# A change to a kernel

A Trainium2 kernel in raw Bass. Each change is traced through the code before it is run; then its result is given, and at the end why.

## The inputs

The reference program's inputs, by name, type and shape:

~~~text
x: float32 [64, 64, 16, 16]
L0_conv_gamma1: float32 [64]
L0_conv_beta1: float32 [64]
L0_conv_w1: float32 [64, 64, 3, 3]
L0_conv_gamma2: float32 [64]
L0_conv_beta2: float32 [64]
L0_conv_w2: float32 [64, 64, 3, 3]
L0_conv_pat: int32 [3, 3]
L0_ffn_router_w: float32 [8, 64]
L0_ffn_w1: float32 [8, 682, 64]
L0_ffn_w2: float32 [8, 64, 682]
L0_ffn_w3: float32 [8, 682, 64]
~~~

## The kernel

This version passes the check below. Parts that the changes do not touch are left out, as marked.

~~~python
from contextlib import ExitStack
import concourse.bass as bass
from concourse import mybir
ALU = mybir.AluOpType
ACT = mybir.ActivationFunctionType
AX = mybir.AxisListType
F32 = mybir.dt.float32
F32R = mybir.dt.float32r
BF16 = mybir.dt.bfloat16
I32 = mybir.dt.int32
ROUND = 1.5 * 2.0 ** 23
LEVELS = 15.0
NOT_CHOSEN = -1e30
def conv_moe_kernel(nc, x, gamma1, beta1, w1, gamma2, beta2, w2, pat, router_w, ew1, ew2, ew3, out):
    N, C, H, W = x.shape
    E, HID, _ = ew1.shape
    HW = H * W
    HALF = N // 2
    S = 512
# ... lines 20 to 24 left out
    GP = 2 * GH
    TOK = N * HW
    TAPS = 9
    ROW = C + 2
    T = 512
    TH = T // 2
    REG = TOK + T
# ... lines 32 to 46 stand in the diff
    xv = x.rearrange("(h p i) c a b -> h p c i (a b)", h=2, i=2 * IMG)
    outv = out.rearrange("(h p i) c a b -> h p c i (a b)", h=2, i=2 * IMG)
    xs = nc.dram_tensor("expert_rows", [E * REG + TH, ROW], F32).ap()
    yout = nc.dram_tensor("result_rows", [2 * TOK, C], F32).ap()
    wsc = nc.dram_tensor("expert_w13", [E * 128, WST], F32).ap()
    w2sc = nc.dram_tensor("expert_w2", [E * 128, KT * C], F32).ap()
    with ExitStack() as ctx:
        def sb(name, shape, dt=F32):
            return ctx.enter_context(nc.sbuf_tensor(name, shape, dt))
        def sem(name):
            return ctx.enter_context(nc.semaphore(name))
        bank = [ctx.enter_context(nc.psum_tensor(f"bank{i}", [128, 512], F32)) for i in range(8)]
        ident = sb("ident", [128, 128])
# ... lines 60 to 63 left out
        before = sb("before", [128, 128], BF16)
# ... lines 65 to 112 left out
        mm = sb("route_pref", [128, GP])
# ... lines 114 to 119 left out
        gate = sb("gates", [128, 2, NS, GH])
        gsum = sb("gate_sum", [128, NS, GH])
        tm = sb("tile_map_work", [128, 8, LV, E])
        run = sb("tile_map_sums", [128, 2, 2 * LV * E])
        th = sb("half_map_work", [128, 6, E])
        tcol = sb("tile_map_col", [128, 5])
        twide = sb("tile_map_wide", [128, 2, 128])
# ... lines 127 to 141 stand in the diff
            n = 1
            for d in shape:
                n *= d
            v = cb[:, free[0]:free[0] + n]
            free[0] += n
            assert free[0] <= NS * S
            if len(shape) == 1:
                return v
            names = "abc"[:len(shape)]
# ... lines 151 to 165 stand in the diff
        gb_in = sem("gamma_beta_in")
        const_p = sem("const_pool")
        const_v = sem("const_vector")
        zero_p = sem("zeroed_pool")
        p_step = sem("pool_step")
        v_step = sem("vector_step")
        cen_rdy = sem("centred_ready")
# ... lines 173 to 197 left out
        qp_rdy = sem("quant_padded_ready")
        cv_rdy = sem("conv_ready")
        c1_rdy = sem("conv1_copied")
        x1_rdy = sem("x1_ready")
# ... lines 202 to 207 left out
        ch_rdy = sem("chosen_ready")
        pos_rdy = sem("positions_ready")
        slot_rdy = sem("slots_ready")
        scat = [sem(f"row_scatter{u}") for u in range(2)]
        rr_rdy = sem("router_rows_centred")
        rT2 = sem("router_turned")
        rwt_rdy = sem("router_T_ready")
# ... lines 215 to 221 stand in the diff
        ex_rdy = sem("exp_ready")
        ex_go = sem("exp_go")
        dummy_out = sem("dummy_out")
        map_rdy = sem("map_cols_ready")
        mapT_rdy = sem("map_turned")
        tmap_rdy = sem("tile_map_ready")
        ends_rdy = sem("region_ends_ready")
# ... lines 229 to 235 stand in the diff
        h3_rdy = sem("h3_ready")
        silu_rdy = sem("silu_ready")
        mul_rdy = sem("hidden_ready")
        w2_rdy = sem("w2_done")
        y_sb = sem("y_copied")
        ro_rdy = sem("rows_out_ready")
        yr_sb = sem("y_rows_ready")
# ... lines 243 to 252 left out
        def wait_apart(eng, sem_, value):
            eng.wait_ge(sem_, value)
            eng.sem_inc(passed, 1)
        def stripe(t, s):
            return t[:, bass.ds(s * S, S)]
        def pipelined(eng, front, back, n):
# ... lines 259 to 263 left out
            with eng.Fori(1, n // 2 - 1) as turn:
                i = 2 * turn
# ... lines 266 to 272 left out
        def pairs(eng, step):
            step(0, first=True)
            with eng.Fori(1, NP - 2) as p:
# ... lines 276 to 278 left out
        def tiles(eng, tile):
            for v in range(4):
                tile(v, v, (0, 0, 0), first=v == 0)
            with eng.Fori(1, NF // 4 - 1) as four:
                for v in range(4):
                    tile(4 * four + v, v, (0, 0, 0))
            tile(NF - 4, 0, (0, 0, 0))
            tile(NF - 3, 1, (0, 0, 0))
            tile(NF - 2, 2, (0, 0, 1))
            tile(NF - 1, 3, (0, 1, 1))
            with eng.Fori(NF // 4, NT // 4 - 1) as four:
                for v in range(4):
                    tile(4 * four + v, v, (1, 1, 1))
            tile(NT - 4, 0, (1, 1, 1))
            tile(NT - 3, 1, (1, 1, 1))
            tile(NT - 2, 2, (1, 1, 1), last=2)
            tile(NT - 1, 3, (1, 1, 1), last=1)
        conv_ps = [bank[0], bank[1]]
        w_bf = [bank[6 + k][:, 128:512].bitcast(BF16)[:, 0:TAPS * C] for k in range(2)]
        h1_ps, h3_ps, y_ps = bank[0:3], bank[3:6], bank[6]
        turn_ps = bank[7]
        def w_bank(b):
            return bank[6 + b % 2]
# ... lines 302 to 311 left out
        def _(sp):
            for p in range(NP):
# ... lines 314 to 318 left out
                if p == 1:
                    for k, w in enumerate((w1, w2)):
# ... lines 321 to 323 left out
            for k, v in enumerate((gamma1, beta1, gamma2, beta2)):
                for h in range(2):
                    sp.dma_start(gb[64 * h:64 * h + 64, k:k + 1],
                                 v.rearrange("(c a) -> c a", a=1)).then_inc(gb_in, 16)
            sp.wait_ge(const_v, 1)
            sp.dma_start(xs[DUMMY:DUMMY + TH, :].rearrange("(p g) c -> p g c", g=2),
                         pad_rows[:]).then_inc(dummy_out, 16)
            sp.wait_ge(w_zero, 1)
# ... lines 332 to 357 stand in the diff
            sp.wait_ge(w_out, 32 * E)
            def scattered(stripes):
# ... lines 360 to 366 stand in the diff
                    src = sp.value_load(at, min_val=0, max_val=DUMMY if two else DUMMY - T)
                    sp.dma_start(xrow[u][:, 2 * i:2 * i + n // 128, :],
                                 xs[bass.ds(src, n), :].rearrange("(p g) c -> p g c", g=n // 128)
                                 ).then_inc(xr_in[i][u], 16)
            def load_weights(j, u, two=0, first=False):
                for i in range(1 + two):
                    at = tmap[0:1, 2 + two, bass.ds(2 * j - 2 * NF + i if two else j, 1)]
# ... lines 374 to 380 stand in the diff
                                 ).then_inc(wt_in[i][u], 16)
            def pad(e):
                end = sp.value_load(ends[0:1, e:e + 1], min_val=0, max_val=DUMMY - TH)
                sp.dma_start(xs[bass.ds(end, TH), :].rearrange("(p g) c -> p g c", g=2), pad_rows[:]).then_inc(pad_out, 16)
            scattered(SNAPS[0])
            for u in range(2):
                load_rows(u, u)
                load_weights(u, u, first=True)
            for j in range(2, NF):
# ... lines 390 to 397 left out
            sp.wait_ge(tmap_rdy, 2)
            sp.wait_ge(pad_out, 16 * E)
            with sp.Fori(NF // 2, NT // 2) as pair_:
                j = 2 * pair_
                for u in range(2):
                    load_rows(j + u, u, two=1)
                    load_weights(j + u, u, two=1)
            for v in range(4):
                sp.wait_ge(y_out[v], 64 * (NT // 4))
# ... lines 407 to 418 left out
        def _(pool):
# ... lines 420 to 423 left out
            made(nc.gpsimd.memset(ident[:], 0.0))
            made(nc.gpsimd.affine_select(out=ident[:], in_=ident[:], compare_op=ALU.not_equal, fill=1.0,
                                         base=0, pattern=[[-1, 128]], channel_multiplier=1))
            made(nc.gpsimd.tensor_copy(ident_bf[:], ident[:]))
# ... lines 428 to 455 left out
            def scatter_row(i):
# ... lines 457 to 462 left out
                nc.gpsimd.indirect_dma_start(
                    xs, bass.IndirectOffsetOnAxis(ap=slot_all[:, s, k * GH + g:k * GH + g + 1], axis=0),
                    rows_all[:, s, g, :], None).then_inc(scat[u], 16)
            def scatter_y(j, v):
                wait_apart(pool, yr_sb, j + 3)
                if j >= 4:
                    wait_apart(pool, y_out[v], 64 * (j // 4))
                for g in range(4):
                    nc.gpsimd.indirect_dma_start(
                        yout, bass.IndirectOffsetOnAxis(ap=dest_all[:, j, g:g + 1], axis=0),
                        yrow[j % RING][:, g, :], None, bounds_check=2 * TOK - 1, oob_is_err=False
                    ).then_inc(y_out[v], 16)
            done = 0
            for j in range(NT):
                upto = min(int(ROWS_AHEAD + ROWS_PER_TILE * j), 2 * GH * NS)
# ... lines 478 to 481 left out
            assert done == 2 * GH * NS
# ... lines 483 to 488 left out
        def _(act):
# ... lines 490 to 494 left out
            def square(p):
                v = p % 2
                for u in range(2):
# ... lines 498 to 502 left out
                    nc.scalar.activation(stripe(yb, s), cen_ps[v][u][:], ACT.Copy).then_inc(y_cen, 1)
# ... lines 504 to 506 left out
            def levels(n):
                if n == 0:
                    act.wait_ge(wrec_rdy, 1)
                    for k in range(2):
                        ins = nc.scalar.activation(wc[:, k, :], wc[:, k, :], ACT.Copy, bias=0.5, scale=wrec[:, k:k + 1])
                elif n == 1:
                    act.wait_ge(wq_rdy, 1)
                    ins = nc.scalar.activation(wc[:], wc[:], ACT.Copy, bias=ROUND, scale=LEVELS)
                elif n == 2:
                    act.wait_ge(wq_rdy, 2)
                    ins = nc.scalar.activation(wc[:], wc[:], ACT.Copy, bias=-ROUND)
                elif n == 3:
                    act.wait_ge(wq_rdy, 3)
                    ins = nc.scalar.activation(wc[:], wc[:], ACT.Copy, bias=-LEVELS, scale=2.0)
                else:
                    k = n - 4
                    act.wait_ge(wmask_rdy, 1)
                    for d in range(2):
                        ins = nc.scalar.activation(wdup[:, k, :, d, :],
                                                   wc[:, k, :].rearrange("o (i t) -> o t i", t=TAPS), ACT.Copy)
                ins.then_inc(wq_rdy, 1)
            def blocks(k):
                act.wait_ge(wT_rdy, k + 1)
                turned = w_bf[k].rearrange("p (t c) -> p t c", t=TAPS)
                nc.scalar.activation(wblk[0:64, k, :, 0:64], turned[0:64], ACT.Copy)
                nc.scalar.activation(wblk[64:128, k, :, 64:128], turned[64:128], ACT.Copy).then_inc(wb_rdy, 1)
# ... lines 533 to 543 left out
            def affine(l, s, u):
                act.wait_ge(qp_rdy, s + l * NS + 1)
                nc.scalar.activation(qt[u][:], stripe(cb if l else yb, s), ACT.Relu,
                                     bias=aff[:, l, 1:2], scale=aff[:, l, 0:1]).then_inc(q_rdy, 1)
            def keep_conv1(s, u):
                act.wait_ge(cv_rdy, s + 3)
                nc.scalar.activation(stripe(cb, s), conv_ps[u][:], ACT.Copy).then_inc(c1_rdy, 1)
# ... lines 551 to 557 left out
            def squares(p):
                for u in range(2):
                    s = 2 * p + u
                    act.wait_ge(x1_rdy, s + 3)
                    nc.scalar.activation(stripe(xb, s), x1[u][:], ACT.Copy).then_inc(x1_kept, 1)
                for u in range(2):
                    act.wait_ge(rT_rdy, 2 * p + u + 1)
                    nc.scalar.activation(sq[:, u, :], rT_ps[u][:], ACT.Square).then_inc(rs_rdy, 1)
            def route(p, first=False, last=0):
                act.wait_ge(rsd_rdy, 2 * p + 1)
                nc.scalar.activation(st[:, 1, :], st[:, 0, :], ACT.Sqrt).then_inc(rsd_rdy, 1)
                if not last:
                    for u in range(2):
# ... lines 571 to 585 stand in the diff
            for s in range(4):
                affine(1, s, s % 2)
            squares(0)
            pairs(act, route)
            act.wait_ge(ex_go, 1)
            nc.scalar.activation(lg[:], lg[:], ACT.Exp).then_inc(ex_rdy, 1)
# ... lines 592 to 605 stand in the diff
                nc.scalar.activation(ysb[u], y_ps[:], ACT.Copy).then_inc(y_sb, 1)
            def tile(j, v, two, first=False, last=0):
                u = v % 2
                if not first:
                    copy_y(j - 1, 1 - u)
                for k in range(KT):
                    silu(j, k)
                if last != 1:
                    copy_xT(j + 1, 1 - u)
            copy_xT(0, 0)
            tiles(act, tile)
            copy_y(NT - 1, 1)
            act.wait_ge(gate_rdy, 1)
            for p in range(NP):
                act.wait_ge(yk_in[p], 32)
                y = yk[0][p].rearrange("p (g c) -> p g c", g=GP)
                for g in range(GP):
                    ins = nc.scalar.activation(y[:, g, :], y[:, g, :], ACT.Copy,
# ... lines 624 to 626 left out
        def _(dve):
            class Chain:
                base = 0
                def begin(self, n=0, per=0):
                    self.at, self.k, self.per = n, 0, per
                    return self
                def __call__(self, ins, *between):
                    self.k += 1
                    ins.then_inc(self.sem, 1)
                    for work in between:
                        work()
                    dve.wait_ge(self.sem, self.base + self.at * self.per + self.k)
                def end(self):
                    assert self.k == self.per, self.k
            def chain(name):
                c = Chain()
                c.sem = sem(name)
                return c
# ... lines 645 to 651 stand in the diff
                dve.sem_inc(s_, 1)
            V.memset(wt[:], 0.0)
            V.memset(w2s[:], 0.0).then_inc(w_zero, 1)
            V.memset(run[:], 0.0)
            one(V.memset(pad_rows[:], 0.0))
            one(V.memset(pad_rows[:, :, C:C + 1], float(1 << 20)))
# ... lines 658 to 664 left out
            one(V.tensor_tensor(centre[:], ident[:], same_half[:], ALU.subtract))
            one(V.tensor_tensor(fold[:], ident[:, 0:C], ident[:, C:2 * C], ALU.add))
# ... lines 667 to 680 left out
            def rstd(c, *between):
                var, sd_, r, w = (st[:, k] for k in range(4))
                fill = [(f,) for f in between] + [()] * (4 - len(between))
                c(V.reciprocal(r, sd_), *fill[0])
                c(V.tensor_tensor(w, var, r, ALU.mult), *fill[1])
                c(V.tensor_tensor(w, w, r, ALU.mult), *fill[2])
                c(V.tensor_scalar(w, w, -0.5, 1.5, ALU.mult, ALU.add), *fill[3])
                c(V.tensor_tensor(r, r, w, ALU.mult))
            ln = chain("vector_layernorm")
# ... lines 690 to 692 left out
            def spread(p):
                c = ln.begin(p, 5)
                dve.wait_ge(sd_rdy, 2 * p + 2)
                rstd(c)
# ... lines 697 to 724 left out
            V.memset(hbuf[HT], 0.0)
# ... lines 726 to 729 left out
            def batch_norm(l, of):
# ... lines 731 to 739 left out
                one(V.tensor_tensor(t[:, 0:1], m2_, t[:, 0:1], ALU.subtract))
# ... lines 741 to 750 left out
                V.scalar_tensor_tensor(aff[:, l, 1:2], gb[:, 2 * l + 1:2 * l + 2], LEVELS, t[:, 3:4],
                                       ALU.mult, ALU.subtract).then_inc(aff_rdy, 1)
            q_chain = chain("vector_quant")
# ... lines 754 to 756 left out
            def quant_pad(l, s, u):
                dve.wait_ge(q_chain.sem, s + l * NS + 1)
                dve.wait_ge(cv_rdy, s + l * NS + 1)
                V.tensor_scalar(qpad[u][:, :, 1:H + 1, 1:W + 1],
                                qt[u][:].rearrange("p (i a b) -> p i a b", i=IMG, a=H), -ROUND, None,
                                ALU.add).then_inc(qp_rdy, 1)
# ... lines 763 to 765 left out
            b_chain = chain("vector_conv1_stats")
            def stats1(s, u):
                dve.wait_ge(c1_rdy, s + 3)
                c = b_chain.begin(s, 1)
                c(V.bn_stats(bn[:, 1, bass.ds(s, 1), :].rearrange("p a n -> p (a n)"), stripe(cb, s)))
# ... lines 771 to 773 left out
            pipelined(dve, lambda s, u: quantise(0, s, u),
                      lambda s, u: None if isinstance(s, int) and s == 0 else stats1(s - 1, 1 - u), NS)
            stats1(NS - 1, 1)
            batch_norm(1, 1.0 / (LEVELS * LEVELS))
            r_chain = chain("vector_route")
            def add_conv(p, u):
# ... lines 780 to 783 left out
                dve.wait_ge(lg_rdy, p + 1)
                V.scalar_tensor_tensor(x1[u][:], conv_ps[u][:], 1.0 / (LEVELS * LEVELS), stripe(xb, s),
                                       ALU.mult, ALU.add).then_inc(x1_rdy, 1)
            def of_pair(t, p):
                v = t[:, bass.ds(2 * p, 2)]
                return v.rearrange("p a g e -> p (a g) e") if len(t.shape) == 4 else v.rearrange("p a g -> p (a g)")
# ... lines 790 to 811 stand in the diff
                        ins = V.tensor_tensor(rows_s[:, :, 0:C], rT_ps[u][:].rearrange("p (g c) -> p g c", c=C),
                                              wideof(st[:, 2, GH * u:GH * u + GH], C), ALU.mult)
                        if u == 1:
                            ins.then_inc(rn_rdy, 1)
                    return work
# ... lines 817 to 829 stand in the diff
                c(V.tensor_reduce(m1[:], ra[:], AX.X, ALU.max), norm_rows(1))
                c(V.tensor_tensor(lgs, ra[:], wideof(m1[:], E), ALU.subtract),
                  lambda: V.tensor_copy(rows_p[:, :, C], token[:]))
                c(V.scalar_tensor_tensor(rb[:], lgs, 0.0, first_pref[:], ALU.is_equal, ALU.mult), next_conv[0])
                c(V.tensor_reduce(mm[:], rb[:], AX.X, ALU.max), next_conv[1])
                c(V.tensor_tensor(oh[:, 0], rb[:], wideof(mm[:], E), ALU.is_equal),
                  lambda: V.tensor_copy(rows_p[:, :, C + 1], mm[:]))
# ... lines 837 to 841 left out
                c(V.tensor_reduce(mm[:], rb[:], AX.X, ALU.max))
                c(V.tensor_tensor(oh[:, 1], rb[:], wideof(mm[:], E), ALU.is_equal))
# ... lines 844 to 849 left out
                c(V.tensor_tensor(rk[:], oh[:], pos[:, 0:GP, :].unsqueeze(1).broadcast_to([128, 2, GP, E]), ALU.mult),
                  lambda: V.tensor_copy(base[:], pos[:, GP, :]),
                  lambda: V.tensor_copy(bases[:, bass.ds(2 * p, 2)], pos[:, GH:GP + 1:GH, :]))
                c(V.tensor_reduce(slot_f[:], rk[:], AX.X, ALU.add))
                V.tensor_copy(slot_all[:, bass.ds(2 * p, 2)].rearrange("p i (k g) -> p k i g", k=2),
# ... lines 855 to 863 left out
            V.memset(mm[:], 0.0).then_inc(ex_go, 1)
            tiles_of, begin, cnt, a, in_, tmp = (tm[:, k] for k in range(6))
            flat = lambda v: v.rearrange("p l e -> p (l e)")
            cum = tm[:, 6]
            one(V.tensor_tensor(cnt, counts, region[:], ALU.subtract))
            V.tensor_copy(ends[:], base[0:1, :]).then_inc(ends_rdy, 1)
            one(V.tensor_scalar(tmp, cnt, -(T / 2 - 0.5), 1.0 / T, ALU.add, ALU.mult))
            one(V.tensor_scalar(cum, tmp, ROUND, -ROUND, ALU.add, ALU.add))
            V.memset(begin[:, 0, :], 0.0)
            one(V.tensor_copy(begin[:, 1:LV, :], cum[:, 0:LV - 1, :]))
            one(V.tensor_tensor(tiles_of, cum, begin, ALU.subtract))
            Z = LV * E
            def less_before(out_, of):
# ... lines 877 to 883 left out
                one(V.tensor_tensor(out_, of, run[:, at, Z:Z + n], ALU.subtract))
            less_before(flat(tmp), flat(tiles_of))
            def place(a_, in_t, less_, n_of, start, rows_, reg, exps, col):
# ... lines 887 to 889 left out
                one(V.scalar_tensor_tensor(a_, a_, float(rows_), start, ALU.mult, ALU.add))
# ... lines 891 to 897 left out
            one(V.tensor_scalar(begin, begin, float(T), None, ALU.mult))
            place(flat(a), flat(in_), flat(tmp), flat(tiles_of), flat(begin), T, flat(region[:]),
# ... lines 900 to 904 left out
            V.tensor_scalar(tmap[:, 2, :], bank[5][0:1, 128:256], 128.0, None, ALU.mult).then_inc(tmap_rdy, 1)
            rest, first, nh, ah, inh, less = (th[:, k] for k in range(6))
            one(V.tensor_scalar(a, tmp, float(NF), 0.0, ALU.add, ALU.max))
            one(V.tensor_tensor(a, a, tiles_of, ALU.min))
            one(V.tensor_reduce(first, a.rearrange("p l e -> p e l"), AX.X, ALU.add))
            one(V.tensor_scalar(first, first, float(T), None, ALU.mult))
            one(V.tensor_tensor(rest, cnt[:, LV - 1, :], first, ALU.subtract))
            one(V.tensor_scalar(nh, rest, TH / 2 - 0.5, 1.0 / TH, ALU.add, ALU.mult))
            one(V.tensor_scalar(nh, nh, ROUND, -ROUND, ALU.add, ALU.add))
            less_before(less, nh)
            place(ah, inh, less, nh, first, TH, region[:, 0, :], expert_no[:, 0, :], 1)
            one(V.tensor_scalar(tcol[:, 4:5], tcol[:, 4:5], -float(DUMMY), float(DUMMY), ALU.mult, ALU.add))
            V.tensor_tensor(tcol[:, 1:2], tcol[:, 1:2], tcol[:, 4:5], ALU.add)
            V.tensor_copy(twide[:, 1, :], tcol[:, 3:4].broadcast_to([128, 128])).then_inc(map_rdy, 1)
            dve.wait_ge(mapT_rdy, 2)
# ... lines 920 to 980 stand in the diff
            one(V.tensor_reduce(gsum[:], lg[:], AX.X, ALU.add))
            one(V.reciprocal(g0, gsum[:]))
            one(V.tensor_tensor(g1, top2[:], g0, ALU.mult))
            one(V.scalar_tensor_tensor(gsum[:], g0, 1e-9, g1, ALU.add, ALU.add))
            one(V.reciprocal(gsum[:], gsum[:]))
            for k in range(2):
# ... lines 987 to 1001 left out
        def _(pe):
            mm = nc.tensor.matmul
            pe.sem_inc(fin_rdy, 8)
            for s_ in (bc_rdy, cv_rdy, w2_rdy, ro_rdy):
                pe.sem_inc(s_, 2)
            for s_ in (var_rdy, lg_rdy):
                pe.sem_inc(s_, 1)
            pe.wait_ge(const_p, 1)
            pe.wait_ge(const_v, 1)
            def centred(p):
                for u in range(2):
# ... lines 1013 to 1016 left out
                    mm(cen_ps[p % 2][u][:], centre[:], stripe(xb, s), start=True, stop=True).then_inc(cen_rdy, 1)
            def var(p):
                pe.wait_ge(sq_rdy, 2 * p + 2)
                for g in range(2 * G):
                    ins = mm(var_ps[p % 2][:, 2 * g:2 * g + 2],
# ... lines 1022 to 1024 left out
            def spread(p):
                pe.wait_ge(rstd_rdy, p + 1)
                for u in range(2):
                    if p >= 1:
                        pe.wait_ge(y_rdy, 2 * p + u)
                    for g in range(G):
                        ins = nc.tensor.transpose(bc_ps[u][:, 128 * g:128 * g + 128],
                                                  wide[:].rearrange("p g c -> p (g c)")[:, S * u + 128 * g:S * u + 128 * g + 128],
                                                  ident[:])
# ... lines 1034 to 1037 left out
            mm(wmt_ps, wmax[:], ident[0:C, 0:C], start=True, stop=True).then_inc(wmt_rdy, 1)
            var(0)
            pe.wait_ge(wmr_rdy, 1)
            mm(wma_ps, wmax_spread[:], ident[0:2, 0:2], start=True, stop=True).then_inc(wma_rdy, 1)
# ... lines 1042 to 1057 left out
            nc.tensor.transpose(bank[7][:, 0:E], rwc[:].rearrange("e d c -> e (d c)"), ident[0:E, 0:E]).then_inc(rT2, 1)
            def pair_up(l):
                pe.wait_ge(agg_rdy, l + 1)
                mm(bank[6][:, 0:2], pair[:], mv2[:, l, :], start=True, stop=True).then_inc(pr_rdy, 1)
            def conv(l, s, u):
                pe.wait_ge(qp_rdy, s + l * NS + 3)
                if l == 0:
                    pe.wait_ge(c1_rdy, s + 1)
                else:
                    pe.wait_ge(x1_rdy, s + 1)
                for t in range(TAPS):
                    ky, kx = divmod(t, 3)
                    ins = mm(conv_ps[u][:], wblk[:, l, t, :], qpad[u][:, :, ky:ky + H, kx:kx + W],
# ... lines 1071 to 1076 left out
            def turn_rows(p):
                pe.wait_ge(rn_rdy, p + 1)
                for u in range(2):
                    pe.wait_ge(x1_rdy, 2 * p + u + 3)
                    for g in range(G):
                        ins = mm(rT_ps[u][:, 128 * g:128 * g + 128], x1[u][:, 128 * g:128 * g + 128],
                                 centre[:], start=True, stop=True)
                    ins.then_inc(rT_rdy, 1)
                for u in range(2):
                    for g in range(G):
                        ins = mm(lg_ps[:, 16 * (G * u + g):16 * (G * u + g) + 16], x1[u][:, 128 * g:128 * g + 128],
                                 rwt[:], start=True, stop=True)
                ins.then_inc(lg_rdy, 1)
            def conv_pair(p):
# ... lines 1091 to 1110 stand in the diff
                if last != 1:
                    turn_rows(p + 1)
                pe.wait_ge(ch_rdy, p + 2)
                mm(pos_ps, before[:], chosen[:].rearrange("p g e -> p (g e)"), start=True, stop=False)
                for g in range(GP):
                    n = GP - g
                    ins = mm(pos_ps[:, E * (g + 1):E * (GP + 1)].rearrange("p (g e) -> p g e", e=E), ones_bf[:],
# ... lines 1118 to 1120 left out
                    conv_pair(p + 2)
            conv_pair(0)
            turn_rows(0)
            conv_pair(1)
            pairs(pe, route)
            for i in range(2):
                pe.wait_ge(map_rdy, i + 1)
# ... lines 1128 to 1140 stand in the diff
                if k == 0:
                    pe.wait_ge(wt_in[0][u], (j - u) * 16 + 32)
                    if two:
# ... lines 1144 to 1160 stand in the diff
                wait_apart(pe, mul_rdy, KT * j + k + 5)
                for e in range(1 + two):
                    rows_ = slice(TH * e, TH * e + (T >> two))
                    for i in range(k, k + 2):
                        h = 64 * (i % 2)
                        ins = mm(y_ps[h:h + 64, rows_], w2buf[e][u][:, i, :], hbuf[i][:, rows_],
                                 start=i < 2 and e == 0, stop=i >= KT - 2 and e == two)
                ins.then_inc(w2_rdy, 1)
            def rows_out(j, u, last=False):
                pe.wait_ge(y_sb, j + 2)
                if not last:
                    pe.wait_ge(xt_sb, j + 2)
                else:
                    pe.wait_ge(yr_sb, j + 2)
                for g in range(4):
                    ins = nc.tensor.transpose(turn_ps[:, 128 * g:128 * g + 128], ysb[u][:, 128 * g:128 * g + 128],
                                              ident[:])
                ins.then_inc(ro_rdy, 1)
# ... lines 1179 to 1192 stand in the diff
                pe.wait_ge(g1_rdy, p + 1)
                pe.wait_ge(o_rdy, 2 * p + 2)
                for u in range(2):
                    for g in range(G):
                        ins = nc.tensor.transpose(fin_ps[p % 2][u][:, 128 * g:128 * g + 128],
                                                  yk[0][p][:, S * u + 128 * g:S * u + 128 * g + 128], ident[:])
                    ins.then_inc(fin_rdy, 1)
_INS = ['x', 'L0_conv_gamma1', 'L0_conv_beta1', 'L0_conv_w1', 'L0_conv_gamma2', 'L0_conv_beta2', 'L0_conv_w2',
        'L0_conv_pat', 'L0_ffn_router_w', 'L0_ffn_w1', 'L0_ffn_w2', 'L0_ffn_w3']
def kernel(**inputs):
# ... lines 1203 to 1208 left out
    for name in _INS:
        a = np.ascontiguousarray(inputs[name])
        arrays[f"in_{name}"] = a
        args.append(nc.dram_tensor(f"in_{name}", a.shape, mb.dt.from_np(a.dtype), kind="ExternalInput").ap())
    shape = inputs['x'].shape
    args.append(nc.dram_tensor("out_0", shape, mb.dt.from_np(np.dtype("float32")), kind="ExternalOutput").ap())
# ... lines 1215 to 1217 left out
~~~

## The check

Each version is built for the chip and then run in the instruction-level simulator with its race detector on. The run must end, and the outputs must be finite and agree with the reference within bounds. A version can fail by a data race, a semaphore race, a deadlock, NaN or inf, wrong values, a read of memory that it has not written, or a refusal by the build. The simulator fills memory that was never written with NaN and refuses most reads of bytes that still belong to an earlier tile.

## Change 1, to the kernel above

~~~diff
--- before.py
+++ after.py
@@ -32,15 +32,15 @@
     DUMMY = E * REG
     SNAPS = tuple(range(4, NS + 1))
     FULL = [(2 * TOK * n // NS - E * (T - 1)) // T // 4 * 4 for n in SNAPS]
-    ROWS_AHEAD, ROWS_PER_TILE = 100, 3.8
-    RING = 8
+    ROWS_AHEAD, ROWS_PER_TILE = 100, 4.5
+    RING = 16
     NF = FULL[-1]
     NH = ((2 * TOK - NF * T) // TH + E - 1 + 1) // 2 * 2
     NT = NF + NH // 2
     HT = HID // 128
     HR = HID - HT * 128
     KT = HT + 1
-    WST = (2 * HT + 1) * 128
+    WST = KT * 128
     LV = len(SNAPS)
     TAIL3 = 64
     assert NS == 16 and C == 64 and E == 8 and KT == 6 and HR <= 64 and NT % 4 == 0
@@ -127,15 +127,14 @@
         expert_of = sb("tile_expert", [128, 2, 128])
         tmap = sb("tile_map", [1, 4, 128], I32)
         ends = sb("region_ends", [1, E], I32)
-        wr = sb("w13_rows", [128, 2, HT, C])
-        wt = sb("w13_tail", [128, C])
+        wr = sb("w13_rows", [128, HT, 2, C])
+        wt = sb("w13_tail", [128, 2, C])
         wr2 = sb("w2_rows", [C, HID])
-        wsp = sb("w13_split", [128, 2 * HT + 1, 2, C], F32R)
-        wstk = sb("w13_stacked", [128, WST], F32R)
+        wstk = sb("w13_stacked", [128, WST])
         w2s = sb("w2_stacked", [128, KT, C])
-        wbuf = [[sb(f"w13_{u}", [128, WST], F32R)[:, :] for u in range(2)]]
+        wbuf = [[sb(f"w13_{u}", [128, WST])[:, :] for u in range(2)]]
         w2buf = [[sb(f"w2_{u}", [128, KT, C])[:, :, :] for u in range(2)]]
-        wbuf.append([wsp[:, :, :, :].rearrange("p t d c -> p (t d c)"), wstk[:, :]])
+        wbuf.append([sb("w13_second", [128, WST])[:, :], wstk[:, :]])
         w2buf.append([yb[:, u * KT * C:(u + 1) * KT * C].rearrange("p (k c) -> p k c", k=KT) for u in range(2)])
         free = [0]
         def carve(*shape):
@@ -151,15 +150,15 @@
             return v.rearrange(f"p ({' '.join(names)}) -> p {' '.join(names)}",
                                **{names[i]: shape[i] for i in range(1, len(shape))})
         xrow = [carve(4, ROW) for u in range(2)]
-        hl = [carve(4, 2, C) for u in range(2)]
         sbuf = [carve(T) for u in range(3)]
         hbuf = [carve(T) for k in range(HT)] + [wide[:].rearrange("p g c -> p (g c)")[:, 0:T]]
         second = [carve(4) for u in range(2)]
         ysb = [carve(T) for u in range(2)]
-        yrow = [carve(4, C) for v in range(4)]
+        yrow = [carve(4, C) for v in range(8)]
+        yrow += [sb(f"result_rows{v}", [128, 4, C])[:, :, :] for v in range(4)]
         yrow += [sq[:, :, :].rearrange("p u (v g c) -> p (u v) g c", v=2, g=4)[:, v] for v in range(4)]
         dest_all = sb("dest_all", [128, NT, 4], I32)
-        xT = [[sb(f"xT_{p}_{u}", [128, T], F32R) for u in range(2)] for p in ("hi_lo", "lo_hi")]
+        xT = [sb(f"xT_{u}", [128, T]) for u in range(2)]
         yk = [[t[:, p * GP * C:(p + 1) * GP * C] for p in range(NP)] for t in (yb, cb)]
         x_in = [sem(f"x_in{u}") for u in range(2)]
         small_in = sem("small_in")
@@ -215,7 +214,6 @@
         w_in = sem("w13_in")
         w2_in = sem("w2_in")
         w_zero = sem("w_zeroed")
-        ws_rdy = sem("w_split_ready")
         wt_ps = sem("w_turned")
         wt_sb = sem("w_stacked")
         w_out = sem("w_out")
@@ -229,7 +227,7 @@
         pad_out = sem("pad_out")
         xr_in = [[sem(f"{n}_rows_in{u}") for u in range(2)] for n in ("tile", "second")]
         wt_in = [[sem(f"{n}_w_in{u}") for u in range(2)] for n in ("tile", "second")]
-        split_rdy = sem("split_ready")
+        dest_rdy = sem("destinations_ready")
         xt_rdy = sem("xT_ready")
         xt_sb = sem("xT_copied")
         h1_rdy = sem("h1_ready")
@@ -332,26 +330,28 @@
             def weights_in(e):
                 for k, w in enumerate((ew1, ew3)):
                     we = w.rearrange("e h c -> e (h c)")
-                    sp.dma_start(wr[:, k, :, :].rearrange("p t c -> p (t c)"),
-                                 we[bass.ds(e, 1), 0:HT * 128 * C].rearrange("a (p n) -> (a p) n", p=128)
+                    sp.dma_start(wr[:, :, k, :],
+                                 we[bass.ds(e, 1), 0:HT * 128 * C].rearrange("a (p t c) -> (a p) t c", p=128, t=HT)
                                  ).then_inc(w_in, 16)
-                    sp.dma_start(wt[TAIL3 * k:TAIL3 * k + HR, :],
-                                 we[bass.ds(e, 1), HT * 128 * C:HID * C].rearrange("a (p n) -> (a p) n", p=HR)
-                                 ).then_inc(w_in, 16)
+                    for h in range(2):
+                        sp.dma_start(wt[TAIL3 * k:TAIL3 * k + HR, h, :],
+                                     we[bass.ds(e, 1), HT * 128 * C:HID * C].rearrange("a (p n) -> (a p) n", p=HR)
+                                     ).then_inc(w_in, 16)
             def weights2_in(e):
                 sp.dma_start(wr2[:], ew2[bass.ds(e, 1), :, :].rearrange("a c h -> (a c) h")).then_inc(w2_in, 16)
             def weights_out(e):
-                sp.dma_start(wsc[bass.ds(e * 128, 128), :], wstk[:].bitcast(F32)).then_inc(w_out, 16)
+                sp.dma_start(wsc[bass.ds(e * 128, 128), :], wstk[:]).then_inc(w_out, 16)
                 sp.dma_start(w2sc[bass.ds(e * 128, 128), :], w2s[:].rearrange("p k c -> p (k c)")).then_inc(w_out, 16)
             weights_in(0)
             weights2_in(0)
             with sp.Fori(0, E - 1) as e:
-                sp.wait_ge(ws_rdy, 2 * e + 2)
+                sp.wait_ge(wt_ps, 3 * e + 2)
                 weights_in(e + 1)
-                sp.wait_ge(wt_sb, 4 * e + 4)
+                sp.wait_ge(wt_ps, 3 * e + 3)
                 weights2_in(e + 1)
+                sp.wait_ge(wt_sb, 3 * e + 3)
                 weights_out(e)
-            sp.wait_ge(wt_sb, 4 * E)
+            sp.wait_ge(wt_sb, 3 * E)
             weights_out(E - 1)
             sp.wait_ge(dummy_out, 16)
             sp.wait_ge(tmap_rdy, 1)
@@ -360,7 +360,10 @@
                 for u in range(2):
                     sp.wait_ge(scat[u], 16 * 2 * GH * ((stripes + 1 - u) // 2))
             def load_rows(j, u, two=0):
-                sp.wait_ge(split_rdy, j + 1)
+                if isinstance(j, int) and j < 4:
+                    sp.wait_ge(dest_rdy, j + 1)
+                if not isinstance(j, int) or j >= 2:
+                    sp.wait_ge(xt_rdy, j - 1)
                 n = T >> two
                 for i in range(1 + two):
                     at = tmap[0:1, two, bass.ds(2 * j - 2 * NF + i if two else j, 1)]
@@ -374,7 +377,7 @@
                     exp = sp.value_load(at, min_val=0, max_val=(E - 1) * 128)
                     if not first and i == 0:
                         sp.wait_ge(h1_rdy, KT * j - KT)
-                    sp.dma_start(wbuf[i][u].bitcast(F32), wsc[bass.ds(exp, 128), :]).then_inc(wt_in[i][u], 16)
+                    sp.dma_start(wbuf[i][u], wsc[bass.ds(exp, 128), :]).then_inc(wt_in[i][u], 16)
                     if not first and i == 0:
                         sp.wait_ge(w2_rdy, KT // 2 * j - KT // 2 + 2)
                     sp.dma_start(w2buf[i][u].rearrange("p k c -> p (k c)"), w2sc[bass.ds(exp, 128), :]
@@ -571,15 +574,15 @@
                         affine(1, 2 * p + 4 + u, u)
                 if not first:
                     wait_apart(act, w_out, 32 * p)
-                for b in range(3):
+                for b in range(2):
                     n = min(512, WST - 512 * b)
-                    act.wait_ge(wt_ps, 4 * p + b + 1)
+                    act.wait_ge(wt_ps, 3 * p + b + 1)
                     nc.scalar.activation(wstk[:, 512 * b:512 * b + n], w_bank(b)[:, 0:n],
                                          ACT.Copy).then_inc(wt_sb, 1)
-                act.wait_ge(wt_ps, 4 * p + 4)
-                nc.scalar.activation(w2s[:, 0:HT, :].rearrange("p k c -> p (k c)"), w_bank(3)[:, 0:HT * C],
+                act.wait_ge(wt_ps, 3 * p + 3)
+                nc.scalar.activation(w2s[:, 0:HT, :].rearrange("p k c -> p (k c)"), w_bank(2)[:, 0:HT * C],
                                      ACT.Copy)
-                nc.scalar.activation(w2s[0:HR, HT, :], w_bank(3)[0:HR, HT * C:KT * C],
+                nc.scalar.activation(w2s[0:HR, HT, :], w_bank(2)[0:HR, HT * C:KT * C],
                                      ACT.Copy).then_inc(wt_sb, 1)
                 if last != 1:
                     squares(p + 1)
@@ -592,14 +595,17 @@
             nc.scalar.activation(top2[:], top2[:], ACT.Exp).then_inc(ex_rdy, 1)
             nc.scalar.activation(silu_first[:], half_col[:, 0:1], ACT.Silu)
             def silu(j, k):
-                m = 128 if k < HT else HR
                 act.wait_ge(h1_rdy, KT * j + k + 1)
-                nc.scalar.activation(sbuf[k % 3][0:m, :], h1_ps[k % 3][0:m, :], ACT.Silu).then_inc(silu_rdy, 1)
+                if k < HT:
+                    nc.scalar.activation(sbuf[k % 3], h1_ps[k % 3][:], ACT.Silu).then_inc(silu_rdy, 1)
+                    return
+                nc.scalar.activation(sbuf[k % 3][0:HR, 0:TH], h1_ps[k % 3][0:HR, 0:TH], ACT.Silu)
+                act.wait_ge(h3_rdy, KT * j + k + 1)
+                nc.scalar.activation(sbuf[k % 3][0:HR, TH:T], h3_ps[k % 3][0:HR, TH:T], ACT.Silu).then_inc(silu_rdy, 1)
             def copy_xT(j, u):
                 act.wait_ge(xt_rdy, j + 1)
-                nc.scalar.activation(xT[0][u][:], turn_ps[:], ACT.Copy)
-                nc.scalar.activation(xT[1][u][0:C, :], turn_ps[C:2 * C, :], ACT.Copy)
-                nc.scalar.activation(xT[1][u][C:2 * C, :], turn_ps[0:C, :], ACT.Copy).then_inc(xt_sb, 1)
+                nc.scalar.activation(xT[u][0:C, :], turn_ps[0:C, :], ACT.Copy)
+                nc.scalar.activation(xT[u][C:2 * C, :], turn_ps[0:C, :], ACT.Copy).then_inc(xt_sb, 1)
             def copy_y(j, u):
                 act.wait_ge(w2_rdy, KT // 2 * j + KT // 2 + 2)
                 act.wait_ge(ro_rdy, j + 1)
@@ -645,7 +651,7 @@
             V = nc.vector
             one = chain("vector_straight").begin()
             dve.sem_inc(o_rdy, 4)
-            for s_ in (qp_rdy, x1_rdy, split_rdy, yr_sb):
+            for s_ in (qp_rdy, x1_rdy, dest_rdy, yr_sb):
                 dve.sem_inc(s_, 2)
             dve.sem_inc(mul_rdy, 3)
             for s_ in (rn_rdy, ch_rdy, y_rdy):
@@ -790,22 +796,8 @@
             def route(p, first=False, last=0):
                 c = r_chain.begin(p, 21)
                 wideof = lambda a, n: a.unsqueeze(2).broadcast_to([128, a.shape[1], n])
-                wr_ = wr[:].rearrange("p k t c -> p (k t) c")
                 rows_p = of_pair(rows_all, p)
                 lgs, m2 = of_pair(lg, p), of_pair(top2, p)
-                def high():
-                    dve.wait_ge(w_in, 64 * p + 64)
-                    V.tensor_copy(wsp[:, 0:2 * HT, 0, :], wr_)
-                    V.tensor_copy(wsp[:, 2 * HT, 0, :], wt[:]).then_inc(ws_rdy, 1)
-                def low(n):
-                    def work():
-                        dve.wait_ge(ws_rdy, 2 * p + 1)
-                        a = slice(4 * n, min(4 * n + 4, 2 * HT))
-                        ins = V.tensor_tensor(wsp[:, a, 1, :], wr_[:, a], wsp[:, a, 0, :].bitcast(F32), ALU.subtract)
-                        if 4 * n + 4 >= 2 * HT:
-                            V.tensor_tensor(wsp[:, 2 * HT, 1, :], wt[:], wsp[:, 2 * HT, 0, :].bitcast(F32), ALU.subtract
-                                            ).then_inc(ws_rdy, 1)
-                    return work
                 def norm_rows(u):
                     def work():
                         rows_s = rows_all[:, bass.ds(2 * p + u, 1)].rearrange("p a g r -> p (a g) r")
@@ -817,13 +809,11 @@
                 next_conv = [lambda u=u: add_conv(p + 1, u) if last != 1 else None for u in range(2)]
                 quant = [lambda f=f, u=u: f(1, 2 * p + 4 + u, u) if not last else None
                          for f in (quant_round, quant_pad) for u in range(2)]
-                assert 2 * HT <= 12
                 dve.wait_ge(rs_rdy, 2 * p + 2)
                 c(V.tensor_reduce(st[:, 0], sq[:].rearrange("p u (g c) -> p (u g) c", c=C), AX.X, ALU.add))
                 V.tensor_scalar(st[:, 0], st[:, 0], 1.0 / C, 1e-5, ALU.mult, ALU.add).then_inc(rsd_rdy, 1)
-                high()
                 dve.wait_ge(rsd_rdy, 2 * p + 2)
-                rstd(c, low(0), low(1), low(2))
+                rstd(c)
                 dve.wait_ge(lg_rdy, p + 2)
                 c(V.tensor_tensor(ra[:], lg_ps.rearrange("p (g e) -> p g e", e=E), wideof(st[:, 2], E), ALU.mult),
                   norm_rows(0))
@@ -920,61 +910,49 @@
             V.tensor_scalar(expert_of[:, 1, :], bank[5][:, 384:512], -1.0, float(E), ALU.mult, ALU.add)
             V.tensor_copy(tmap[:, 1, :], bank[5][0:1, 256:384])
             V.tensor_scalar(tmap[:, 3, :], bank[5][0:1, 384:512], 128.0, None, ALU.mult).then_inc(tmap_rdy, 1)
-            d_chain = chain("vector_split")
-            def split(j, u, two=0):
-                c = d_chain.begin(j, 2)
+            d_chain = chain("vector_destinations")
+            def destinations(j, u, two=0):
+                c = d_chain.begin(j, 1)
                 dve.wait_ge(xr_in[0][u], (j - u) * 8 + 16)
                 if two:
                     dve.wait_ge(xr_in[1][u], (j - NF - u) * 8 + 16)
-                if not isinstance(j, int) or j >= 2:
-                    dve.wait_ge(xt_rdy, j - 1)
-                xr = xrow[u][:, :, 0:C]
                 n = 4 >> two
                 for i in range(1 + two):
                     at = bass.ds(2 * j - 2 * NF + i if two else j, 1)
                     ins = V.tensor_scalar(second[u][:, n * i:n * i + n], xrow[u][:, n * i:n * i + n, C + 1],
                                           expert_of[:, two, at], float(TOK), ALU.not_equal, ALU.mult)
                 c(ins)
-                V.tensor_tensor(dest_all[:, bass.ds(j, 1), :].rearrange("p a g -> p (a g)"), second[u][:],
-                                xrow[u][:, :, C], ALU.add)
-                c(V.tensor_copy(hl[u][:, :, 0, :].bitcast(F32R), xr))
-                V.tensor_tensor(hl[u][:, :, 1, :], xr, hl[u][:, :, 0, :], ALU.subtract).then_inc(split_rdy, 1)
+                V.tensor_tensor(dest_all[:, j, :], second[u][:], xrow[u][:, :, C], ALU.add).then_inc(dest_rdy, 1)
                 c.end()
-            def hidden(j, u, k):
-                n = KT * j + k
-                m = 128 if k < HT else HR
-                dve.wait_ge(silu_rdy, n + 1)
+            def hidden(j, k):
+                dve.wait_ge(silu_rdy, KT * j + k + 1)
+                dve.wait_ge(h3_rdy, KT * j + k + 1)
+                dve.wait_ge(w2_rdy, KT // 2 * j + k // 2)
                 if k < HT:
-                    dve.wait_ge(h3_rdy, HT * j + k + 1)
-                    h3 = h3_ps[k % 3][:]
-                else:
-                    h3 = h1_ps[k % 3][TAIL3:TAIL3 + HR, :]
-                dve.wait_ge(w2_rdy, KT // 2 * j + k // 2)
-                V.tensor_tensor(hbuf[k][0:m, :], sbuf[k % 3][0:m, :], h3, ALU.mult).then_inc(mul_rdy, 1)
+                    V.tensor_tensor(hbuf[k], sbuf[k % 3], h3_ps[k % 3][:], ALU.mult).then_inc(mul_rdy, 1)
+                    return
+                for i, ps in enumerate((h1_ps, h3_ps)):
+                    rows_ = slice(TH * i, TH * i + TH)
+                    ins = V.tensor_tensor(hbuf[k][0:HR, rows_], sbuf[k % 3][0:HR, rows_],
+                                          ps[k % 3][TAIL3:TAIL3 + HR, rows_], ALU.mult)
+                ins.then_inc(mul_rdy, 1)
             def rows_out(j, v, r):
                 dve.wait_ge(ro_rdy, j + 3)
-                if not isinstance(j, int) or j >= RING:
+                if j >= RING:
                     dve.wait_ge(y_out[v], 16 * (j - v - RING + 4))
                 V.tensor_reduce(yrow[r], turn_ps[:].rearrange("p (g h c) -> p g c h", g=4, h=2), AX.X,
                                 ALU.add).then_inc(yr_sb, 1)
-            def tile(j, r, prev=True):
-                u = r % 2
+            def tile(j):
                 for k in range(KT):
-                    hidden(j, u, k)
-                    if k == 1 and prev:
-                        rows_out(j - 1, (r - 1) % 4, (r - 1) % RING)
-                if not isinstance(j, int) or j + 2 < NT:
-                    split(j + 2, u, 1 if isinstance(j, int) and j + 2 >= NF else 0)
-            split(0, 0)
-            split(1, 1)
-            for j in range(RING + 1):
-                tile(j, j % RING, prev=j > 0)
-            turns = (NF - 2 - RING - 1) // RING
-            with dve.Fori(1, turns + 1) as turn:
-                for r in range(RING):
-                    tile(RING * turn + r + 1, (r + 1) % RING)
-            for j in range(RING * (turns + 1) + 1, NT):
-                tile(j, j % RING)
+                    hidden(j, k)
+                    if k == 1 and j:
+                        rows_out(j - 1, (j - 1) % 4, (j - 1) % RING)
+                if j + 2 < NT:
+                    destinations(j + 2, j % 2, 1 if j + 2 >= NF else 0)
+            destinations(0, 0)
+            destinations(1, 1)
+            for j in range(NT):
+                tile(j)
             rows_out(NT - 1, 3, (NT - 1) % RING)
             g0, g1 = gate[:, 0], gate[:, 1]
             dve.wait_ge(ex_rdy, 2)
@@ -1091,20 +1069,21 @@
                 for u in range(2):
                     conv(1, 2 * p + u, u)
             def stack_weights(p):
-                pe.wait_ge(ws_rdy, 2 * p + 2)
-                for b in range(3):
-                    if b == 2:
-                        pe.wait_ge(wt_sb, 4 * p + 1)
-                    for t in range(4 * b, min(4 * b + 4, 2 * HT + 1)):
-                        ins = nc.tensor.transpose(w_bank(b)[:, 128 * (t % 4):128 * (t % 4) + 128],
-                                                  wsp[:, t, :, :].bitcast(F32).rearrange("p d c -> p (d c)"), ident[:])
-                    ins.then_inc(wt_ps, 1)
+                pe.wait_ge(w_in, 96 * p + 96)
+                if not isinstance(p, int) or p:
+                    pe.wait_ge(wt_sb, 3 * p)
+                for t in range(KT):
+                    to = w_bank(t // 4)[:, 128 * (t % 4):128 * (t % 4) + 128]
+                    rows_ = wr[:, t] if t < HT else wt[:]
+                    ins = nc.tensor.transpose(to, rows_.rearrange("p k c -> p (k c)"), ident[:])
+                    if t % 4 == 3 or t == HT:
+                        ins.then_inc(wt_ps, 1)
                 pe.wait_ge(w2_in, 16 * p + 16)
-                wait_apart(pe, wt_sb, 4 * p + 2)
+                wait_apart(pe, wt_sb, 3 * p + 1)
                 w2v = wr2[:, 0:HT * 128].rearrange("c (p t) -> c t p", t=HT)
                 for t in range(HT):
-                    nc.tensor.transpose(w_bank(3)[:, C * t:C * t + C], w2v[:, t, :], ident[0:C, 0:C])
-                nc.tensor.transpose(w_bank(3)[0:HR, C * HT:C * KT], wr2[:, HT * 128:HID],
+                    nc.tensor.transpose(w_bank(2)[:, C * t:C * t + C], w2v[:, t, :], ident[0:C, 0:C])
+                nc.tensor.transpose(w_bank(2)[0:HR, C * HT:C * KT], wr2[:, HT * 128:HID],
                                     ident[0:C, 0:C]).then_inc(wt_ps, 1)
             def route(p, first=False, last=0):
                 stack_weights(p)
@@ -1128,13 +1107,14 @@
                 mm(bank[5][0:1, 256 * i:256 * i + 128], tcol[:, i:i + 1], ident[:], start=True, stop=True)
                 mm(bank[5][:, 256 * i + 128:256 * i + 256], twide[:, i, :], ident[:], start=True, stop=True
                    ).then_inc(mapT_rdy, 1)
-            def turn(j, u, first=False):
-                pe.wait_ge(split_rdy, j + 3)
+            def turn(j, u, two=0, first=False):
+                pe.wait_ge(xr_in[0][u], (j - u) * 8 + 16)
+                if two:
+                    pe.wait_ge(xr_in[1][u], (j - NF - u) * 8 + 16)
                 if not first:
-                    pe.wait_ge(yr_sb, j + 1)
+                    wait_apart(pe, yr_sb, j + 1)
                 for g in range(4):
-                    ins = nc.tensor.transpose(turn_ps[:, 128 * g:128 * g + 128],
-                                              hl[u][:, g, :, :].rearrange("p d c -> p (d c)"), ident[:])
+                    ins = nc.tensor.transpose(turn_ps[0:C, 128 * g:128 * g + 128], xrow[u][:, g, 0:C], ident[:])
                 ins.then_inc(xt_rdy, 1)
             def up(j, u, k, two=0):
                 n = KT * j + k
@@ -1144,17 +1124,15 @@
                         pe.wait_ge(wt_in[1][u], (j - NF - u) * 16 + 32)
                     pe.wait_ge(xt_sb, j + 1)
                 pe.wait_ge(mul_rdy, n + 1)
-                if k < HT:
-                    parts = ((h1_ps, k, h1_rdy), (h3_ps, HT + k, h3_rdy))
-                else:
-                    parts = ((h1_ps, 2 * HT, h1_rdy),)
-                for ps, c, rdy in parts:
-                    for i in range(1 + two):
-                        rows_ = slice(TH * i, TH * i + (T >> two))
-                        for p in range(2):
-                            ins = mm(ps[k % 3][:, rows_], wbuf[i][u][:, 128 * c:128 * c + 128], xT[p][u][:, rows_],
-                                     start=p == 0, stop=p == 1)
-                    ins.then_inc(rdy, 1)
+                cols = slice(128 * k, 128 * k + 128)
+                for i in range(1 + two if k < HT else 1):
+                    for h, ps, rdy in ((0, h1_ps, h1_rdy), (1, h3_ps, h3_rdy)):
+                        half = slice(C * h, C * h + C)
+                        rows_ = slice(TH * i, TH * i + (T >> two)) if k < HT else slice(TH * h, TH * h + TH)
+                        w = wbuf[i if k < HT else h if two else 0][u]
+                        ins = mm(ps[k % 3][:, rows_], w[half, cols], xT[u][half, rows_], start=True, stop=True)
+                        if i == two or k == HT:
+                            ins.then_inc(rdy, 1)
             def down(j, u, k, two=0):
                 if k == 0:
                     pe.wait_ge(y_sb, j + 1)
@@ -1179,14 +1157,16 @@
             def tile(j, v, two, first=False, last=0):
                 u = v % 2
                 for k in range(KT):
+                    if first and k == 2:
+                        pe.wait_ge(tmap_rdy, 2)
                     up(j, u, k, two[0])
                     if k == 2 and not first:
                         rows_out(j - 1, 1 - u)
                 if last != 1:
-                    turn(j + 1, 1 - u, first)
+                    turn(j + 1, 1 - u, two[1], first)
                 for k in range(0, KT, 2):
                     down(j, u, k, two[0])
-            turn(0, 0, True)
+            turn(0, 0, first=True)
             tiles(pe, tile)
             rows_out(NT - 1, 1, True)
             for p in range(NP):
~~~

### Trace

1. The diff, hunk by hunk.
- Constants: `RING` 8→16, `ROWS_PER_TILE` 4.5, `WST` = 6·128 = 768.
- Buffers: `wr`, `wt` reshaped; `wsp`, `hl`, one `xT` pair, `split_rdy`, `ws_rdy` gone; `w13_second`, four `result_rows` and `dest_rdy` added.
- SP: tail weights loaded twice; waits on `wt_ps`, `wt_sb`; `load_rows` waits on `dest_rdy`, `xt_rdy`; `load_weights` drops a bitcast.
- ACT: two stacking blocks; `silu` at k = HT reads two banks; `copy_xT` makes two copies.
- DVE: `high`/`low` gone; `destinations`, `hidden`, `rows_out` rewritten and unrolled.
- PE: `stack_weights`, `turn` and `up` rewritten, `up` with 64-row operands; a `tmap_rdy` wait.

2. Carving. `cb` holds 16·512 = 8192 elements. Carved: 528 (`xrow`) + 1536 (`sbuf`) + 2560 (`hbuf`) + 8 (`second`) + 1024 (`ysb`) + 2048 (eight `yrow`) = 7704. It fits. The ring has 8+4+4 = 16 entries, equal to `RING`. The other tensors shrink: `wsp` alone was 11·2·64·4 = 5632 bytes per partition, so no space sum is needed.

3. Stacking counts. Per expert `w_in` gets 2·(16+32) = 96, and PE waits `96 * p + 96`. `wt_ps` rises at t = 3, at t = 5 and after w2: three per expert. ACT waits 3p+1, 3p+2, 3p+3 and adds three to `wt_sb`. SP reloads `wr` and `wt` after 3e+2, the last transpose that reads them, and `wr2` after 3e+3. Bank 6 is reused for w2 after `wt_sb` 3p+1, and the next expert waits `wt_sb` 3p. `wstk` is rewritten by ACT only after `w_out` 32p. These counts close.

4. Layout. `wr[:, t]` holds rows 5p+t of w1 and w3, so the transpose puts w1 on partitions 0-63 and w3 on 64-127. `w2v` uses `(p t)`, the same permutation. The tail is copied for both h, so each half holds w1's tail at columns 0 and w3's at 64. At k = HT, half 0 produces tokens 0:256 in `h1_ps` and half 1 produces tokens 256:512 in `h3_ps`. `silu` and `hidden` read exactly those ranges. With `two`, half 1 takes `wbuf[1]`, the second expert. The values are consistent.

5. PSUM. The two 64-row matmuls of a step go to banks k%3 and 3+k%3, so different row tiles never write one bank. Reuse waits `mul_rdy` n+1 with base 3, meaning hidden n-3 is done, and `hidden` has both `silu_rdy` and `h3_rdy` behind it. `h3_rdy` now rises six times per tile, and `KT * j + k + 1` matches. `bank[5]` is first written at k = 2 of tile 0, after `tmap_rdy` 2, which follows DVE's map reads. This closes.

6. Does `load_rows` overwrite `xrow` while DVE reads it, since `dest_rdy` is waited on only for j < 4? For j = 4 the wait is `xt_rdy` 3, which is turn(2). That turn waited `yr_sb` 3, the increment of rows_out(0) in DVE tile 1. destinations(2) sits at the end of DVE tile 0, ahead of it. The Trainium skill (PSUM page) makes the VectorE queue strict FIFO, and the `yr_sb` increment is on an instruction behind the read. The same relation holds for general j. This closes on that queue order.

7. `turn_ps`. turn(n) waits `yr_sb` n+1, which is rows_out(n-2); in tile j, turn(j+1) therefore waits for rows_out(j-1), just transposed. For tile 0, up(0) has already waited `xt_sb` 1 before turn(1). `xT[1-u]` is rewritten after `xt_rdy` j+2, and that turn follows all matmuls of tile j-1 on PE, which complete in program order. This closes.

8. Result ring. At j = 16, v = 0, DVE waits `y_out[0]` 16·(16-0-16+4) = 64, the four scatters of tile 0. Pool waits for the earlier batch of the same v before issuing the next one, so the count cannot be met by mixed batches.

9. Weight buffers. SP has `sp.wait_ge(h1_rdy, KT * j - KT)` and then `sp.dma_start(wbuf[i][u], wsc[...])`. For j = 2 the value is 6. `h1_rdy` has no initial increment among the printed `pe.sem_inc` lines, and `silu` waits for 1 at j = 0, k = 0. Tile 0 therefore gives values 1 to 6, and 6 comes at k = HT. Which instruction gives it? In the new `up`, the loop is `for h, ps, rdy in ((0, h1_ps, h1_rdy), (1, h3_ps, h3_rdy))` and each matmul at k = HT increments its own `rdy`. The value 6 comes on completion of the h = 0 matmul. The h = 1 matmul follows and reads `w[64:128, 640:768]` of `wbuf[0][0]`. Before the change, k = HT had only h1 parts, and its last matmul carried the increment.

10. Does another wait cover the h = 1 read? For a general j, `load_rows` waits `xt_rdy` j-1, turn(j-2), issued in PE tile j-3 before tile j-2's matmuls. `w2_rdy` 3j-1 would cover it, being tile j-2's last `down` with base 2, but that wait stands after the `wbuf[0]` DMA. SP's preceding load, for j-1, waited `w2_rdy` 3(j-1)-1, which only covers tile j-3. `dest_rdy` is a DVE count and ceases after j = 3. Lines 390 to 397, in the first loop, are left out. The later `sp.Fori(NF // 2, NT // 2)` is printed whole: `load_rows`, then `load_weights`, with nothing between.

11. That loop, u = 0, i = 0, takes j = NF first. The wait is 6·NF-6, given by the h = 0 tail matmul of tile NF-2. The DMA writes all 128 partitions and 768 columns of `wbuf[0][0]`. At NF-2 the tile has `two` = 0, so `w = wbuf[0][u]` for h = 1 too, the same buffer. For later tiles with `two`, h = 1 reads `wbuf[1][u]`, whose DMA is behind the `w2_rdy` wait and is safe. So the conflict is at full tiles, the printed instances being j = NF and NF+1 and, unless unseen lines add a wait, every j from 2. PE finishing matmuls in order does not help: the signal is on the earlier one, and nothing makes the DMA wait for the later one. A typical schedule probably ends the matmul before DMA bytes land, so values may survive, but no order exists.

12. Ranking. Counts, layout, space and PSUM reuse close. The unordered pair is the tail h = 1 matmul's read of `wbuf[0][u]` against SP's reload released by `h1_rdy`. It is present on every schedule as a missing order. The forecast is a data race reported by the race detector, first at the reloads of the first-set weight buffers.

Verdict before the run: it fails with a data race (chance of passing: 14 in 100).

### Result

The version failed with a data race.

~~~text
RaceCondition: Single-core race (core 0)
WRITE(w13_0) without proper synchronization with prior op READ(w13_0) which is PE instruction #835, but this WRITE is only synchronized with PE instructions through #834. The current op is SDMA packets on HWDGE queue of SP (qSPDynamicHW) engines 0,1,2,3,4,5,6,7,8,9,10,11,12,13,14,15 (#108 on engine 0).
Prior Instruction I-9522 :  PE Matmult out=[dt.float32@bank5_set+256:[[512, 128], [1, 256]]] in=[dt.float32@xT_0_set+33024:[[512, 64], [1, 256]], dt.float32@w13_0_set+49792:[[768, 64], [1, 128]]] start_tensor_calc=True stop_tensor_calc=True tile_size=(64, 128) tile_position=(64, 0)  update:S[h3_ready]++1
Current Instruction I-247 :  SP DMACopy out=[dt.float32@w13_0_set:[[768, 128], [1, 768]], R64[SP_bcreg0_lo:SP_bcreg0_hi]] in=[dt.float32@expert_w13_set:R[SP_tmp_245][[768, 128], [1, 768]], R64[SP_bcreg0_lo:SP_bcreg0_hi]] queue=qSPDynamicHW mode=Copy oob_is_err=True cce_op=AluOpType.bypass single_packet=False ant_dge_precooked=True  update:S[tile_w_in0]+=16
~~~

## Trying a fix

Step 9 found it: PE #835, reading `w13_0` at `tile_position=(64, 0)` and raising `h3_ready`, is the h = 1 tail matmul; I-247's reload is ordered only through #834, its h = 0 partner. The reload must wait for `h3_rdy`, whose sixth increment per tile follows both reads.

~~~diff
--- before.py
+++ after.py
@@ -377,5 +377,5 @@
                     exp = sp.value_load(at, min_val=0, max_val=(E - 1) * 128)
                     if not first and i == 0:
-                        sp.wait_ge(h1_rdy, KT * j - KT)
+                        sp.wait_ge(h3_rdy, KT * j - KT)
                     sp.dma_start(wbuf[i][u], wsc[bass.ds(exp, 128), :]).then_inc(wt_in[i][u], 16)
                     if not first and i == 0:
~~~

`h3_rdy` starts at 0 and rises six times per tile, so `KT * j - KT` is reached at tile j-2's last `up` matmul, after every read of `wbuf[0][u]`. That matmul needs nothing from load j, so no deadlock arises. `wbuf[1][u]` stays behind the `w2_rdy` wait. ACT and DVE already wait for both counts at k = HT. What remains is a fault hidden by this early stop, or one in left-out lines. Chance of passing: 85 in 100.

The patched version passed the check.

The run confirms the new wait: the race is gone and no other fault showed; it was not run on a chip. The patch cures it, and the reload gives up only its overlap with the h = 1 tail matmul. Moving the `w2_rdy` wait ahead would over-order. The forecast's "ACT and DVE already wait for both counts" is wrong for DVE: `hidden` waits `silu_rdy` and `h3_rdy`, `h1_rdy` only through ACT.

## Why change 1 failed

A write into an operand buffer must be ordered after its last reader; the race message names the pair that lacks this order. Completion in program order (the Trainium skill, tensor engine page) makes the later matmul's count cover the earlier one, never the reverse. Before the change, k = HT had only h1 parts and the last carried the increment.

On a chip nothing orders the pair either. The skill gives about 0.6 µs to an HWDGE first byte, which likely lets the matmul finish, but a usual delay is not an order; damage is unclear and not run.

The trace in hindsight. Steps 9 to 11 decided it and hold. Step 2's "The other tensors shrink" is wrong tensor by tensor: `wt` doubles, and `w13_second` and four `result_rows` are new. Only the sum outside the carved area falls, by 17408 - 7424 = 9984 bytes per partition, so its conclusion stands. Lines 390 to 397 were left out, so step 11 rested on the printed second loop. The message does not say which j its DMA belongs to; its low id I-247 makes the first loop likely. The remark that the matmul "probably" ends before bytes land was a guess, not run. The patched version's pass settles, for the simulator, the closed doubts on `xrow`, `turn_ps` and the result ring.

To carry over. When a group of matmuls is split so that different instructions increment different semaphores, recheck every wait that frees an operand buffer: it must count an increment that can come only after the last read of the buffer, be it the last reader's own or that of an instruction ordered after it.
